# A change to a kernel

A Trainium2 kernel in raw Bass. Each change is traced through the code before it is run; then its result is given, and at the end why.

## The inputs

From the reference program:

~~~python
kernel_name = 'mk_adj_ffn_d1_adj_r2_6c1e4a'
~~~

The reference program's inputs, by name, type and shape:

~~~text
x: float32 [2048, 512]
adj: float32 [2048, 2048]
L0_gnn_W_seq: float32 [512, 512]
L0_gnn_a1: float32 [32]
L0_gnn_a2: float32 [32]
L0_gnn_W_out: float32 [512, 512]
L0_gnn_b_out: float32 [512]
L0_ffn_g1: float32 [512]
L0_ffn_w_qkv: float32 [512, 1536]
L0_ffn_w_o: float32 [512, 512]
L0_ffn_g2: float32 [512]
L0_ffn_w_router: float32 [512, 8]
L0_ffn_w1: float32 [8, 512, 1024]
L0_ffn_w2: float32 [8, 1024, 512]
~~~

## The kernel

This version passes the check below. Parts that the changes do not touch are left out, as marked.

~~~python
from contextlib import ExitStack
import concourse.bass as bass
import numpy as np
from concourse import mybir
F32 = mybir.dt.float32
F32R = mybir.dt.float32r
BF16 = mybir.dt.bfloat16
I32 = mybir.dt.int32
U32 = mybir.dt.uint32
ALU = mybir.AluOpType
ACT = mybir.ActivationFunctionType
AX = mybir.AxisListType.X
ds = bass.ds
P = 128
N, D = 2048, 512
T = N // P
KD = D // P
H, DH = 16, 32
LN_EPS, RMS_EPS = 1e-5, 1e-6
ALPHA = 0.2
BANK = 512
# ... lines 22 to 29 left out
    def sb(self, name, shape, dt=F32):
        return self.ctx.enter_context(self.nc.sbuf_tensor(f"{self.name}_{name}", shape, dt))
# ... lines 32 to 35 left out
        self.eng, self.sem, self.n = eng, sem, 0
# ... lines 37 to 43 left out
def stage_sequence(nc, sem, keep, x, adj, w_seq, a1, a2):
    seq, adjT, s1, s2 = keep["seq"], keep["adjT"], keep["s1"], keep["s2"]
    with Stage(nc, "a") as st:
        X = keep["V"]
# ... lines 48 to 63 left out
        link, sd_ready, ve_ready = sem("a_link"), sem("a_sd_ready"), sem("a_ve_ready")
# ... lines 65 to 71 left out
        ident, ident_b = keep["ident"], keep["ident_b"]
        consts = keep["consts_ready"]
        with nc.Block() as block:
# ... lines 75 to 87 left out
            def _(pool):
# ... lines 89 to 91 left out
                for m in (ident, ident_b):
                    pool.affine_select(out=m[:, :], in_=m[:, :], compare_op=ALU.not_equal, fill=1.0,
                                       base=0, pattern=[[-1, P]], channel_multiplier=1).then_inc(consts, 1)
            @block.scalar
            def _(act):
# ... lines 97 to 102 left out
                def store(t):
                    act.wait_ge(turned[t % 2], t // 2 + 1)
                    act.activation(adjT[:, :, t * P:(t + 1) * P],
                                   ps_a[t % 2][:, :].rearrange("p (j q) -> p j q", q=P),
                                   ACT.Copy).then_inc(stored[t % 2], 1)
# ... lines 108 to 119 left out
            def _(dve):
# ... lines 121 to 132 left out
                for t in range(T):
                    dve.tensor_scalar(X[:, t, :], X[:, t, :], mv[:, t, 0:1], rstd[:, t:t + 1],
                                      ALU.subtract, ALU.mult).then_inc(xn_ready, 1)
                dve.wait_ge(a_in, 32)
                for t in range(T):
# ... lines 138 to 145 left out
                    for n in range(2):
                        dve.tensor_tensor(prod[n][:, :, :], sv, arow[n][:, None, :].to_broadcast([P, H, DH]),
                                          ALU.mult).then_inc(prod_done, 1)
                    for n, s in enumerate((s1, s2)):
                        dve.wait_ge(prod_done, 4 * t + n + 1)
                        dve.tensor_reduce(s[:, t, :], prod[n][:, :, :], AX, ALU.add).then_inc(prod_done, 1)
                    dve.wait_ge(prod_done, 4 * t + 4)
            @block.tensor
            def _(pe):
# ... lines 155 to 164 left out
                def turn(t):
# ... lines 166 to 192 left out
def stage_factors(nc, sem, keep, uac_dram):
    s1, s2, ident = keep["s1"], keep["s2"], keep["ident"]
    fB, fD, bias, Dp = (keep[n] for n in ("B", "D", "bias", "Dp"))
    with Stage(nc, "f") as st:
# ... lines 197 to 200 left out
        M = st.sb("M", [P, H])
# ... lines 202 to 207 left out
        link, pm_ready, pmT, dg_ready, M_full = (sem("f_" + n) for n in ("link", "pm", "pmT", "dg", "M"))
        sv_ready, u_ready, ac_ready, d_ready, exp_done, turned, rows_ready, rows_out = (
            sem("f_" + n) for n in ("sv", "u", "ac", "d", "exp", "turned", "rows", "out"))
        with nc.Block() as block:
            @block.vector
            def _(dve):
                lk = Link(dve, link)
                lk(dve.memset(ones[:, :], 1.0))
                dve.tensor_reduce(pm[:, :], s2[:, :, :].rearrange("p t h -> p h t"), AX, ALU.max).then_inc(pm_ready, 1)
                dve.wait_ge(pmT, 1)
                lk(dve.tensor_reduce(gm[:, :], p0[0:H, 0:P], AX, ALU.max))
                dve.tensor_scalar(dg[:, :], ident[0:H, 0:H], gm[:, :], None, ALU.mult).then_inc(dg_ready, 1)
# ... lines 220 to 222 left out
                dve.sem_inc(sv_ready, 1)
# ... lines 224 to 226 left out
                dve.sem_inc(u_ready, 1)
# ... lines 228 to 230 left out
                dve.sem_inc(ac_ready, 1)
# ... lines 232 to 241 left out
            def _(act):
# ... lines 243 to 246 left out
                act.activation(uac[:, 1:3, :, :], uac[:, 1:3, :, :], ACT.Exp).then_inc(exp_done, 1)
            @block.tensor
            def _(pe):
                pe.wait_ge(pm_ready, 1)
                pe.transpose(p0[0:H, 0:P], pm[:, :], ident[:, :]).then_inc(pmT, 1)
                pe.wait_ge(link, 1)
# ... lines 253 to 255 left out
                for n in range(6):
                    if n == 0:
                        pe.wait_ge(u_ready, 1)
                    if n == 2:
                        pe.wait_ge(exp_done, 1)
# ... lines 261 to 271 left out
def stage_masks(nc, sem, keep, uac_dram, near_dram):
# ... lines 273 to 275 left out
    with Stage(nc, "m") as st:
# ... lines 277 to 280 left out
        R = work[:, :].rearrange("p (t c) -> p t c", t=T)
        U = work[:, 0:2 * BANK].rearrange("p (n i) -> p n i", n=2)
        S = [st.sb(f"S{i}", [P, T, SPLITS, C], BF16) for i in range(2)]
# ... lines 284 to 295 left out
        setup, link = sem("m_setup"), sem("m_link")
# ... lines 297 to 308 left out
        with nc.Block() as block:
            @block.gpsimd
            def _(pool):
                pool.memset(pick[:, :, :], 1.0).then_inc(setup, 1)
                pool.memset(pick3[:, :], 0.0).then_inc(setup, 1)
                pool.memset(dscale[:, :], 0.0).then_inc(setup, 1)
                for r in range(2):
                    pool.memset(den[r][:, :, :], 0.0).then_inc(setup, 1)
                pool.wait_ge(setup, 5)
                pool.affine_select(out=pick[:, :, :], in_=pick[:, :, :], compare_op=ALU.is_ge, fill=0.0, base=0,
                                   pattern=[[-TILE, 4], [0, TILE]], channel_multiplier=1).then_inc(setup, 1)
                for s in range(SPLITS):
                    pool.affine_select(out=pick3[:, :], in_=pick3[:, :], compare_op=ALU.not_equal, fill=1.0,
                                       base=-H * s, pattern=[[-1, H]], channel_multiplier=1).then_inc(setup, 1)
                    pool.wait_ge(setup, 7 + s)
                pool.affine_select(out=pick[:, :, :], in_=pick[:, :, :], compare_op=ALU.is_ge, fill=0.0, base=5,
                                   pattern=[[TILE, 4], [0, TILE]], channel_multiplier=-1).then_inc(setup, 1)
            @block.sync
            def _(sp):
                def row(n, h):
                    return uac_dram[n, h:h + 1, :]
                def load_u(h):
# ... lines 331 to 334 left out
                    sp.dma_start(ub[h % 2][:, :], row(0, h).to_broadcast([P, N])).then_inc(u_in[h % 2], 16)
                def load_scales(h):
                    if h >= 1:
                        sp.wait_ge(h_ready, h)
                    else:
                        sp.wait_ge(setup, 10)
# ... lines 341 to 353 left out
                def store(h):
                    sp.wait_ge(h_ready, h + 1)
                    for c in range(4):
                        sp.dma_start(hT[TILE * (h % 4):TILE * (h % 4 + 1), h // 4, c * BANK:(c + 1) * BANK],
                                     U[c * TILE:(c + 1) * TILE, 0, :]).then_inc(h_sent, 16)
# ... lines 359 to 381 left out
            def _(dve):
# ... lines 383 to 396 left out
                def negate(h):
# ... lines 398 to 400 left out
                    dve.tensor_scalar(den[r][:, :, SPLITS:2 * SPLITS], S[r][:, :, :, 2 * DH + 1], -1.0, None,
                                      ALU.mult).then_inc(s_ready[r], 1)
# ... lines 403 to 416 left out
                def take(h):
# ... lines 418 to 421 left out
                    dve.tensor_tensor(dsum[:, :], dn[h % 2][:, :], dscale[:, :], ALU.mult).then_inc(dsum_ready, 1)
                    lk(dve.tensor_tensor(U[:, :, :], bd[h % 2][:, :].rearrange("p (n i) -> p n i", n=2),
                                         scale[:, :, :], ALU.mult))
                    dve.sem_inc(taken[h % 2], 1)
                    lk(dve.tensor_tensor(U[:, 0, :], U[:, 0, :], U[:, 1, :], ALU.add))
                def divide(h):
# ... lines 428 to 430 left out
                    dve.tensor_tensor(U[:, 0, :], U[:, 0, :], rec[:, :], ALU.mult).then_inc(h_ready, 1)
# ... lines 432 to 434 left out
                def near_scale(c):
# ... lines 436 to 438 left out
                    cut = slice(c * BANK, (c + 1) * BANK)
                    dve.tensor_tensor(crow[0:H, cut], crow[0:H, cut], gbank[c][0:H, :], ALU.mult).then_inc(near_ready, 1)
# ... lines 441 to 447 left out
                dve.wait_ge(setup, 10)
# ... lines 449 to 471 left out
            def _(pe):
# ... lines 473 to 480 left out
                def spread(out, lhs, rhs, c, **flags):
# ... lines 482 to 486 left out
                pe.wait_ge(setup, 10)
# ... lines 488 to 491 left out
                for h in range(H):
# ... lines 493 to 499 left out
                    for j in range(T):
                        n = h * T + j
                        first, last = j == 0, j == T - 1
# ... lines 503 to 521 left out
                    pe.sem_inc(full[r], 1)
                total(H - 1)
def stage_gnn_output(nc, sem, keep, x, w_out, b_out, g1, xe_dram):
    hT, X1, xgT, mv, rstd, ident = (keep[n] for n in ("hT", "X1", "xgT", "mv", "rstd", "ident"))
    with Stage(nc, "o") as st:
# ... lines 527 to 540 left out
        link, full, low_ready, exp_ready, x1_ready = (sem("o_" + n) for n in ("link", "full", "low", "exp", "x1"))
        ve_ready, sd_ready, y_ready, ms_ready, xg_ready, t_full, t_ready = (
            sem("o_" + n) for n in ("ve", "sd", "y", "ms", "xg", "tf", "tr"))
        with nc.Block() as block:
# ... lines 545 to 579 left out
            def _(dve):
                lk = Link(dve, link)
# ... lines 582 to 601 left out
                dve.sem_inc(ve_ready, 1)
                dve.wait_ge(sd_ready, 1)
                root_of_inverse(dve, lk, rstd, sd, ve)
                for t in range(T):
                    dve.tensor_scalar(Y[:, t, :], X1[:, t, :], mv[:, t, 0:1], rstd[:, t:t + 1],
                                      ALU.subtract, ALU.mult).then_inc(y_ready, 1)
                dve.wait_ge(ms_ready, T)
                lk(dve.tensor_scalar(ve[:, :], ms[:, :], 1.0 / D, RMS_EPS, ALU.mult, ALU.add))
                dve.sem_inc(ve_ready, 1)
                dve.wait_ge(sd_ready, 2)
                root_of_inverse(dve, lk, rms, sd, ve)
                for t in range(T):
                    dve.scalar_tensor_tensor(Y[:, t, :], Y[:, t, :], rms[:, t:t + 1], grow[:, :],
                                             ALU.mult, ALU.mult).then_inc(xg_ready, 1)
            @block.tensor
            def _(pe):
# ... lines 618 to 628 left out
                for t in range(T):
# ... lines 630 to 632 left out
                    for k in range(KD):
                        mm = pe.transpose(ps_t[t % 2][:, k * P:(k + 1) * P], Y[:, t, k * P:(k + 1) * P], ident[:, :])
                    mm.then_inc(t_full, 1)
EXPERTS, FFN, TOP, CAP = 8, 1024, 2, 640
ROWS = 3 * DH
NC = N // BANK
def stage_qkv(nc, sem, keep, w_qkv, cos, sin, parts_dram):
    xgT, V = keep["xgT"], keep["V"]
    with Stage(nc, "q") as st:
        W = st.sb("w", [P, KD, 3 * D])
        C, S = st.sb("cos", [P, N]), st.sb("sin", [P, N])
        raw = [st.sb(f"raw{i}", [P, BANK]) for i in range(2)]
        swap = [st.sb(f"swap{i}", [P, BANK]) for i in range(2)]
        turn = [st.sb(f"turn{i}", [P, BANK]) for i in range(2)]
# ... lines 647 to 651 left out
        link, full, v_done, raw_ready, cos_done, parts_ready = (
            sem("q_" + n) for n in ("link", "full", "v", "raw", "cosd", "parts"))
        sent = [sem(f"q_sent{i}") for i in range(2)]
        jobs = [(m, g, c) for m in range(2) for g in range(KD) for c in range(NC)]
        with nc.Block() as block:
            @block.sync
            def _(sp):
# ... lines 659 to 663 left out
                for n, (m, g, c) in enumerate(jobs):
                    sp.wait_ge(parts_ready, n + 1)
                    for z, part in enumerate((hi, lo)):
                        sp.dma_start(parts_dram[2 * m + z, g * P:(g + 1) * P, c * BANK:(c + 1) * BANK],
                                     part[n % 2][:, :].bitcast(F32)).then_inc(sent[n % 2], 16)
# ... lines 669 to 671 left out
            def _(pe):
# ... lines 673 to 680 left out
                for n, (m, g, c) in enumerate(jobs):
# ... lines 682 to 698 left out
                    act.wait_ge(full, T + n + 1)
                    if n >= 2:
                        act.wait_ge(cos_done, n - 1)
                        act.wait_ge(parts_ready, n - 1)
                    act.activation(raw[n % 2][:, :], ps[n % 4][:, :], ACT.Copy).then_inc(raw_ready, 1)
            @block.gpsimd
            def _(pool):
                pool.wait_ge(t_in, 32)
                for n, (m, g, c) in enumerate(jobs):
                    pool.wait_ge(raw_ready, n + 1)
                    if n >= 2:
                        pool.wait_ge(parts_ready, n - 1)
                    pool.tensor_tensor(turn[n % 2][:, :], raw[n % 2][:, :], C[:, c * BANK:(c + 1) * BANK],
                                       ALU.mult).then_inc(cos_done, 1)
            @block.vector
            def _(dve):
                lk = Link(dve, link)
                dve.wait_ge(t_in, 32)
                for n, (m, g, c) in enumerate(jobs):
                    r = n % 2
                    dve.wait_ge(raw_ready, n + 1)
                    lk(dve.stream_shuffle(swap[r][:, :], raw[r][:, :], [d ^ 1 for d in range(32)]))
                    lk(dve.tensor_tensor(swap[r][:, :], swap[r][:, :], S[:, c * BANK:(c + 1) * BANK], ALU.mult))
                    dve.wait_ge(cos_done, n + 1)
                    lk(dve.tensor_tensor(swap[r][:, :], swap[r][:, :], turn[r][:, :], ALU.add))
                    if n >= 2:
                        dve.wait_ge(sent[r], 32 * (n // 2))
                    lk(dve.tensor_copy(hi[r][:, :], swap[r][:, :]))
                    dve.tensor_tensor(lo[r][:, :], swap[r][:, :], hi[r][:, :].bitcast(F32), ALU.subtract).then_inc(parts_ready, 1)
def stage_attention(nc, sem, keep, parts_dram, o_dram):
    V, ident, ident_b = keep["V"], keep["ident"], keep["ident_b"]
    SCALE = float(DH) ** -0.5
    BIG = -1e30
    STEPS = []
    for c in range(NC):
# ... lines 734 to 748 stand in the diff
        Q = [[st.sb(f"Q{r}{hh}", [P, N], F32R) for hh in range(2)] for r in range(2)]
        K = [[st.sb(f"K{r}{hh}", [P, N], F32R) for hh in range(2)] for r in range(2)]
        v = [st.sb(f"v{r}", [P, T, 2, DH]) for r in range(2)]
        E = [[st.sb(f"E{s}{hh}", [P, 2, BANK]) for hh in range(2)] for s in range(2)]
# ... lines 753 to 764 stand in the diff
        v_free = [sem(f"t_v_free{r}") for r in range(2)]
# ... lines 766 to 808 stand in the diff
                main(LAST, 0, (LAST, 1))
                main(LAST, 1, None)
                for i in range(2):
                    sp.wait_ge(o_sent[i], 32 + 32 * (H // 2) * NC // 2)
            @block.gpsimd
            def _(pool):
                pool.memset(triq[:, :], 0.0).then_inc(setup, 1)
                pool.memset(trik[:, 0:P], BIG).then_inc(setup, 1)
                pool.memset(trik[:, P:2 * P], 0.0).then_inc(setup, 1)
                pool.memset(ones[:, :], 1.0).then_inc(setup, 1)
                pool.wait_ge(setup, 8)
                pool.affine_select(out=triq[:, :], in_=triq[:, :], compare_op=ALU.is_ge, fill=BIG,
                                   base=0, pattern=[[-1, P]], channel_multiplier=1).then_inc(setup, 1)
                pool.affine_select(out=trik[:, P:2 * P], in_=trik[:, P:2 * P], compare_op=ALU.is_ge, fill=BIG,
                                   base=0, pattern=[[1, P]], channel_multiplier=-1).then_inc(setup, 1)
                for r in range(2):
                    pool.sem_inc(v_free[r], 1)
                with pool.Fori(0, H // 4) as j:
                    for r in range(2):
                        pool.wait_ge(v_free[r], j + 1)
                        col = (j * 4 + 2 * r) * DH
                        pool.tensor_copy(v[r][:, :, :, :].rearrange("p t h d -> p t (h d)"),
                                         V[:, :, ds(col, 2 * DH)]).then_inc(v_in[r], 1)
            @block.scalar
            def _(act):
                for hh in range(2):
                    act.sem_inc(exp_done[hh], 1)
                def main(j, r):
                    base = j * (2 * NS) + r * NS
                    for s, (c, kt, off, w) in enumerate(STEPS):
                        for hh in range(2):
                            act.wait_ge(s_full[hh], base + s + 1)
                            act.wait_ge(pv_done, base + s + 1)
                            act.activation(E[s % 2][hh][:, :, 0:w],
                                           ps_s[hh][:, :].rearrange("p (b n) -> p b n", b=2)[:, :, 0:w],
                                           ACT.Exp, scale=SCALE).then_inc(exp_done[hh], 1)
                with act.Fori(0, H // 4) as j:
                    for r in range(2):
                        main(j, r)
            @block.vector
            def _(dve):
                lk = Link(dve, link)
                for r in range(2):
# ... lines 852 to 858 stand in the diff
                def copy(j, r, c):
                    i = c % 2
# ... lines 861 to 894 stand in the diff
                    main(j, 1, (j + 1, 0))
                lk.restart()
                main(LAST, 0, (LAST, 1))
                main(LAST, 1, None)
# ... lines 899 to 923 stand in the diff
                    for b in range(2):
                        o = b * BANK
                        mm = pe.matmul(ps_s[hh][:, o:o + w], K[r][hh][0:K1, (kt + b) * P:(kt + b + 1) * P],
                                       Q[r][hh][0:K1, q0:q0 + w], start=True, stop=not diag)
                        if diag and b == 0:
                            mm = pe.matmul(ps_s[hh][:, o:o + P], ident_b[:, :], trik[:, P:2 * P], start=False, stop=True)
                        if diag and b == 1:
                            mm = pe.matmul(ps_s[hh][:, o:o + 2 * P], ident_b[:, :], trik[:, :], start=False, stop=True)
                    mm.then_inc(s_full[hh], 1)
# ... lines 933 to 944 stand in the diff
                            mm = pe.matmul(ps_o[c % 2][g:g + DH, off:off + w], lhs, E[s % 2][hh][:, b, 0:w],
                                           start=(kt + b == 0), stop=(kt + b == 4 * c + 3))
# ... lines 947 to 979 stand in the diff
                main(LAST, 0, (LAST, 1))
                main(LAST, 1, None)
def stage_router(nc, sem, keep, w_o, g2, w_router, o_dram, rec_dram, res_dram):
    X1, Z, mv, rstd, prob, ident = (keep[n] for n in ("X1", "Z", "mv", "rstd", "prob", "ident"))
    with Stage(nc, "r") as st:
        W, Wr = st.sb("w", [P, KD, D]), st.sb("wr", [P, KD, EXPERTS])
        oT = st.sb("oT", [P, KD, N])
        share = st.sb("share", [P, H * N // P])
        by = [st.sb(f"by{c}", [P, KD, BANK]) for c in range(2)]
        grow = st.sb("grow", [P, D])
        y0 = [st.sb(f"y0{i}", [P, D]) for i in range(2)]
        square = st.sb("square", [P, D])
        zT = [st.sb(f"zT{i}", [P, KD, P]) for i in range(2)]
        ms, ve, sd, rms = (st.sb(n, [P, T]) for n in ("ms", "ve", "sd", "rms"))
        lg = st.sb("lg", [P, T, EXPERTS])
        top, total = st.sb("top", [P, T, 1]), st.sb("total", [P, T, 1])
        ps = [st.ps(f"p{i}", [P, BANK]) for i in range(4)]
        ps_t = [st.ps(f"t{i}", [P, BANK]) for i in range(2)]
        ps_l = st.ps("l", [P, BANK])
        o_in = [sem(f"r_o_in{c}") for c in range(NC)]
        by_in = [sem(f"r_by_in{c}") for c in range(2)]
        den_in, share_ready, share_out, o_ready = (sem("r_" + n) for n in ("den_in", "share", "share_out", "o_ready"))
        w_in, link, full, y_ready, ms_ready, ve_ready, sd_ready, z_ready, zT_full, zT_ready = (
            sem("r_" + n) for n in ("w_in", "link", "full", "y", "ms", "ve", "sd", "z", "zTf", "zTr"))
        lg_full, res_ready, res_out, shifted, exp_done = (sem("r_" + n) for n in ("lg", "res", "res_out", "shift", "exp"))
        with nc.Block() as block:
            @block.sync
            def _(sp):
                ov = o_dram.rearrange("(h d) n -> h d n", d=DH + 1)
                sp.dma_start(share[:, :], ov[:, DH, :].rearrange("h (b q) -> h b q", b=P // H)).then_inc(den_in, 16)
                ok = ov.rearrange("(k g) d n -> g d k n", k=KD)
                for c in range(NC):
                    for g in range(P // DH):
                        sp.dma_start(oT[g * DH:(g + 1) * DH, :, c * BANK:(c + 1) * BANK],
                                     ok[g, 0:DH, :, c * BANK:(c + 1) * BANK]).then_inc(o_in[c], 16)
# ... lines 1015 to 1023 left out
            def _(pool):
                pool.wait_ge(share_ready, 1)
                pool.dma_start(rec_dram.rearrange("h (b q) -> (h b) q", b=P // H), share[:, :]).then_inc(share_out, 16)
                pool.wait_ge(share_out, 16)
                rv = rec_dram.rearrange("(k g) n -> g k n", k=KD)
                for c in range(NC):
                    if c >= 2:
                        pool.wait_ge(o_ready, c - 1)
                    for g in range(P // DH):
                        pool.dma_start(by[c % 2][g * DH:(g + 1) * DH, :, :],
                                       rv[g, :, c * BANK:(c + 1) * BANK].partition_broadcast(DH)).then_inc(by_in[c % 2], 16)
# ... lines 1035 to 1038 left out
            def _(pe):
# ... lines 1040 to 1055 left out
                for t in range(T):
# ... lines 1057 to 1059 left out
                    for k in range(KD):
                        mm = pe.transpose(ps_t[t % 2][:, k * P:(k + 1) * P], Z[:, t, k * P:(k + 1) * P], ident[:, :])
# ... lines 1062 to 1066 left out
            def _(act):
# ... lines 1068 to 1081 left out
                act.activation(lg[:, :, :], lg[:, :, :], ACT.Exp).then_inc(exp_done, 1)
            @block.vector
            def _(dve):
                lk = Link(dve, link)
                dve.wait_ge(den_in, 16)
                dve.reciprocal(share[:, :], share[:, :]).then_inc(share_ready, 1)
                for t in range(T):
                    if t % 4 == 0:
                        c = t // 4
                        dve.wait_ge(o_in[c], 16 * (P // DH))
                        dve.wait_ge(by_in[c % 2], 16 * (P // DH) * (c // 2 + 1))
                        part = oT[:, :, c * BANK:(c + 1) * BANK]
                        dve.tensor_tensor(part, part, by[c % 2][:, :, :], ALU.mult).then_inc(o_ready, 1)
                    lk(dve.tensor_scalar(y0[t % 2][:, :], X1[:, t, :], mv[:, t, 0:1], rstd[:, t:t + 1],
                                         ALU.subtract, ALU.mult))
# ... lines 1097 to 1099 left out
                lk(dve.tensor_scalar(ve[:, :], ms[:, :], 1.0 / D, RMS_EPS, ALU.mult, ALU.add))
                dve.sem_inc(ve_ready, 1)
# ... lines 1102 to 1104 left out
                for t in range(T):
                    dve.wait_ge(res_ready, t + 1)
                    dve.scalar_tensor_tensor(Z[:, t, :], Z[:, t, :], rms[:, t:t + 1], grow[:, :],
                                             ALU.mult, ALU.mult).then_inc(z_ready, 1)
                dve.wait_ge(lg_full, T)
                pl = ps_l[:, 0:T * EXPERTS].rearrange("p (t e) -> p t e", e=EXPERTS)
                lk(dve.tensor_reduce(top[:, :, :], pl, AX, ALU.max))
                lk(dve.tensor_tensor(lg[:, :, :], pl, top[:, :, :].to_broadcast([P, T, EXPERTS]), ALU.subtract))
                dve.sem_inc(shifted, 1)
                dve.wait_ge(exp_done, 1)
                lk(dve.tensor_reduce(total[:, :, :], lg[:, :, :], AX, ALU.add))
                lk(dve.reciprocal(total[:, :, :], total[:, :, :]))
                lk(dve.tensor_tensor(prob[:, :, :], lg[:, :, :], total[:, :, :].to_broadcast([P, T, EXPERTS]), ALU.mult))
FAR = 1 << 20
def stage_slots(nc, sem, keep, xe_dram):
    Z, prob, gate, place = (keep[n] for n in ("Z", "prob", "gate", "place"))
    E = EXPERTS
    with Stage(nc, "s") as st:
# ... lines 1123 to 1128 left out
        more = st.sb("more", [P, E], I32)
        room = st.sb("room", [P, E])
        first = st.sb("first", [P, E])
        onesb, before = st.sb("onesb", [P, P], BF16), st.sb("before", [P, P], BF16)
# ... lines 1133 to 1135 left out
        index = st.sb("index", [P, 2, T], U32)
        ps_c = st.ps("c", [P, BANK])
        ps_p = st.ps("p", [P, BANK])
        setup, link, hit_ready, counted, kept_ready, placed, index_ready, scattered = (
            sem("s_" + n) for n in ("setup", "link", "hit", "counted", "kept", "placed", "index", "scattered"))
        BITS = list(range(29, -1, -1))
        flat = lambda a: a[:, :, :].rearrange("p t e -> p (t e)")
        with nc.Block() as block:
            @block.gpsimd
            def _(pool):
                pool.memset(lower[:, :, :], 1.0).then_inc(setup, 1)
                pool.memset(onesb[:, :], 1.0).then_inc(setup, 1)
                pool.memset(before[:, :], 1.0).then_inc(setup, 1)
                for e in range(E):
                    pool.memset(first[:, e:e + 1], float(e * CAP)).then_inc(setup, 1)
                pool.wait_ge(setup, 3 + E)
                pool.affine_select(out=lower[:, :, :], in_=lower[:, :, :], compare_op=ALU.is_gt, fill=0.0,
                                   base=0, pattern=[[1, E], [-1, E]], channel_multiplier=0).then_inc(setup, 1)
                pool.affine_select(out=before[:, :], in_=before[:, :], compare_op=ALU.is_gt, fill=0.0,
                                   base=0, pattern=[[1, P]], channel_multiplier=-1).then_inc(setup, 1)
                for c in range(TOP):
                    pool.wait_ge(index_ready, c + 1)
                    for t in range(T):
                        pool.indirect_dma_start(out=xe_dram, out_offset=bass.IndirectOffsetOnAxis(ap=index[:, c, t:t + 1], axis=0),
# ... lines 1160 to 1163 left out
            def _(dve):
                lk = Link(dve, link)
                dve.wait_ge(setup, 5 + E)
                mine = prob[:, :, :, None].to_broadcast([P, T, E, E])
                other = prob[:, :, None, :].to_broadcast([P, T, E, E])
                dve.tensor_tensor(above[:, :, :, :], other, mine, ALU.is_gt)
                lk(dve.tensor_tensor(equal[:, :, :, :], other, mine, ALU.is_equal))
                lk(dve.tensor_tensor(equal[:, :, :, :], equal[:, :, :, :],
                                     lower[:, None, :, :].to_broadcast([P, T, E, E]), ALU.mult))
                lk(dve.tensor_tensor(above[:, :, :, :], above[:, :, :, :], equal[:, :, :, :], ALU.add))
                lk(dve.tensor_reduce(rank[:, :, :], above[:, :, :, :], AX, ALU.add))
                lk(dve.tensor_scalar(sel[:, :, :], rank[:, :, :], TOP - 0.5, None, ALU.is_lt))
                lk(dve.tensor_tensor(G[:, :, :], prob[:, :, :], sel[:, :, :], ALU.mult))
                lk(dve.memset(thr[:, :], 0))
                for n, bit in enumerate(BITS):
# ... lines 1179 to 1182 left out
                    lk(dve.tensor_reduce(room[:, :], ps_c[:, 0:T * E].rearrange("p (t e) -> p e t", e=E), AX, ALU.add))
                    lk(dve.tensor_scalar(more[:, :], room[:, :], CAP - 0.5, None, ALU.is_gt))
                    lk(dve.copy_predicated(thr[:, :], more[:, :], cand[:, :]))
# ... lines 1186 to 1189 left out
                dve.sem_inc(hit_ready, 1)
                lk(dve.tensor_tensor(tie[:, :, :], tie[:, :, :], sel[:, :, :], ALU.mult))
                lk(dve.tensor_copy(keptb[:, :, :], tie[:, :, :]))
                dve.sem_inc(kept_ready, 1)
                dve.wait_ge(counted, len(BITS) + 1)
                lk(dve.tensor_reduce(room[:, :], ps_c[:, 0:T * E].rearrange("p (t e) -> p e t", e=E), AX, ALU.add))
# ... lines 1196 to 1202 left out
                dve.sem_inc(kept_ready, 1)
# ... lines 1204 to 1206 left out
                for c in range(TOP):
# ... lines 1208 to 1218 left out
                    dve.sem_inc(index_ready, 1)
            @block.tensor
            def _(pe):
                pe.wait_ge(setup, 5 + E)
# ... lines 1223 to 1235 left out
HC = CAP // 2
def stage_experts(nc, sem, keep, w1, w2, xe_dram, ye_dram):
    ident = keep["ident"]
    with Stage(nc, "e") as st:
# ... lines 1240 to 1260 left out
        with nc.Block() as block:
            @block.sync
            def _(sp):
                def load(e, first=False):
                    if not first:
                        sp.wait_ge(w1_ready, e * 4)
                    sp.dma_start(w1r[:, :, :], w1[ds(e, 1), :, :].rearrange("e (k p) f -> p (e k) f", p=P)).then_inc(w1_in, 16)
                    if not first:
                        sp.wait_ge(x_full, e * ST)
                    sp.dma_start(xe[:, :, :], xe_dram[ds(e * CAP, CAP), :].rearrange("(s p) d -> p s d", p=P)).then_inc(xe_in, 16)
                    if not first:
                        sp.wait_ge(w2_ready, e * 4)
                    sp.dma_start(w2r[:, :, :], w2[ds(e, 1), :, :].rearrange("e (f p) d -> p (e f) d", p=P)).then_inc(w2_in, 16)
# ... lines 1274 to 1277 left out
            def _(pool):
                with pool.Fori(0, EXPERTS) as e:
                    for s in range(ST):
                        pool.wait_ge(y_ready, e * ST + s + 1)
                        pool.dma_start(ye_dram[ds(e * CAP + s * P, P), :], ye[s % 2][:, :]).then_inc(y_sent[s % 2], 16)
                        pool.wait_ge(y_sent[s % 2], e * (16 * (3 if s % 2 == 0 else 2)) + 16 * (s // 2 + 1))
            def split_plan(eng, which, e, n, high):
                raw, parts, cut, arrived, used, hs, rs = (
                    (w1r, w1s, w1c, w1_in, w1_used, w1_high, w1_ready) if which == 1 else
                    (w2r, w2s, w2c, w2_in, w2_used, w2_high, w2_ready))
                if high:
# ... lines 1289 to 1291 left out
                    eng.activation(cut(parts[0], n), cut(raw, n), ACT.Copy).then_inc(hs, 1)
# ... lines 1293 to 1318 left out
            def _(dve):
                def inputs(e):
                    for n in range(4):
                        split_plan(dve, 1, e, n, False)
                    for s in range(ST):
                        dve.wait_ge(x_high, e * ST + s + 1)
                        cut = xT[0][:, :, s * P:(s + 1) * P]
# ... lines 1326 to 1328 left out
                def hidden(e):
                    for n in range(HN):
# ... lines 1331 to 1334 left out
                        cut = slice(half * HC, (half + 1) * HC)
                        dve.scalar_tensor_tensor(hT[1][:, f, cut], ps_h[n % 4][:, 0:HC], 0.0,
                                                 hT[0][:, f, cut].bitcast(F32), ALU.max, ALU.subtract).then_inc(h_ready, 1)
# ... lines 1338 to 1356 left out
            def _(pe):
                pe.sem_inc(w1_used, 1)
                pe.sem_inc(w2_used, 1)
                def turn(e, first=False):
# ... lines 1361 to 1369 left out
                def hidden(e, first=False):
# ... lines 1371 to 1388 left out
                    pe.sem_inc(w1_used, 1)
                def outputs(e, first=False):
# ... lines 1391 to 1405 left out
                    pe.sem_inc(w2_used, 1)
# ... lines 1407 to 1416 left out
def stage_combine(nc, sem, keep, res_dram, ye_dram, out):
    gate, place = keep["gate"], keep["place"]
    R = 4
    with Stage(nc, "c") as st:
        base = st.sb("base", [P, T, D])
        part = [[st.sb(f"part{i}{c}", [P, D]) for c in range(TOP)] for i in range(R)]
        base_in = [sem(f"c_base_in{i}") for i in range(4)]
        got = [sem(f"c_got{i}") for i in range(R)]
        link, used, done, sent = (sem("c_" + n) for n in ("link", "used", "done", "sent"))
        rv = res_dram.rearrange("(t p) d -> p t d", p=P)
        ov = out.rearrange("(t p) d -> p t d", p=P)
        with nc.Block() as block:
            @block.sync
            def _(sp):
                for c in range(4):
                    sp.dma_start(base[:, 4 * c:4 * c + 4, :], rv[:, 4 * c:4 * c + 4, :]).then_inc(base_in[c], 16)
                for t in range(0, T, 2):
                    sp.wait_ge(done, t + 2)
                    sp.dma_start(ov[:, t:t + 2, :], base[:, t:t + 2, :]).then_inc(sent, 16)
# ... lines 1436 to 1446 left out
            def _(dve):
                lk = Link(dve, link)
                for t in range(T):
# ... lines 1450 to 1455 left out
                    dve.sem_inc(used, 1)
                    dve.sem_inc(done, 1)
# ... lines 1458 to 1464 left out
def program(nc, ins, outs, scratch, upto=99):
    sems = {}
    ctx = ExitStack()
    with ctx:
        def sem(name):
            if name not in sems:
                sems[name] = nc.alloc_semaphore(name=name)
            return sems[name]
        def recycle():
            nc.clear_and_free_semaphores(list(sems.values()))
# ... lines 1475 to 1478 left out
            keep["ident"], keep["ident_b"] = whole.sb("ident", [P, P]), whole.sb("ident_b", [P, P], BF16)
# ... lines 1480 to 1529 left out
~~~

## The check

Each version is built for the chip and then run in the instruction-level simulator with its race detector on. The run must end, and the outputs must be finite and agree with the reference within bounds. A version can fail by a data race, a semaphore race, a deadlock, NaN or inf, wrong values, a read of memory that it has not written, or a refusal by the build. The simulator fills memory that was never written with NaN and refuses most reads of bytes that still belong to an earlier tile.

## Change 1, to the kernel above

~~~diff
--- before.py
+++ after.py
@@ -734,15 +734,41 @@
         STEPS += [(c, kt, 0, BANK) for kt in range(0, 4 * c, 2)]
         STEPS += [(c, 4 * c, 0, BANK), (c, 4 * c + 2, 2 * P, 2 * P)]
     NS = len(STEPS)
+    BEGIN = {c: min(s for s in range(NS) if STEPS[s][0] == c) for c in range(NC)}
     END = {c: max(s for s in range(NS) if STEPS[s][0] == c) for c in range(NC)}
-    PIECES = [(hh, t, ch, BANK if ch < t // 4 else (t % 4 + 1) * P)
-              for hh in range(2) for t in range(T) for ch in range(t // 4 + 1)]
-    NP = len(PIECES)
-    FROM, TO = 3, 16
-    share = [0] * NS
-    for p in range(NP):
-        share[FROM + p * (TO - FROM) // NP] += 1
-    GAPS = 4
+    def pieces(c):
+        return [(hh, t, ch, BANK if ch < t // 4 else (t % 4 + 1) * P)
+                for hh in range(2) for t in range(4 * c, 4 * c + 4) for ch in range(c + 1)]
+    ENTRIES, LATE = [], 2
+    for c in range(NC):
+        mine = [("piece", p) for p in pieces(c)]
+        if c:
+            mine.insert(LATE, ("turn", c - 1))
+        ENTRIES += mine
+    ENTRIES.append(("turn", NC - 1))
+    NE = len(ENTRIES)
+    LAST_OF = {c: max(i for i, (kind, p) in enumerate(ENTRIES) if kind == "piece" and p[1] // 4 == c) for c in range(NC)}
+    TURN = {c: ENTRIES.index(("turn", c)) for c in range(NC)}
+    ahead = LAST_OF[1] + 1 + 20 + 1
+    spread = [[0, 0, 0] for _ in range(NS)]
+    left = NE - ahead - 1
+    for s in range(9):
+        for g, n in enumerate((1, 1, 2)):
+            more = 1 if ENTRIES[ahead + sum(map(sum, spread))][0] == "turn" else 0
+            spread[s][g] = n + more
+    assert sum(map(sum, spread)) == left, (left, spread)
+    OWN = [list(x) for x in spread]
+    OWN[9][2] = 1
+    NEXT = [[0, 0, 0] for _ in range(NS)]
+    NEXT[9][2] = 2
+    NEXT[10] = [2, 2, 2]
+    at = 8
+    for s in range(11, NS):
+        for g, n in enumerate((1, 1, 2)):
+            more = 1 if any(e[0] == "turn" for e in ENTRIES[at:at + n]) else 0
+            NEXT[s][g] = n + more
+            at += n + more
+    assert at == ahead, (at, ahead)
     K1 = ROWS + 1
     OUT = DH + 1
     with Stage(nc, "t") as st:
@@ -753,12 +779,13 @@
         ones = st.sb("ones", [P, DH])
         triq, trik = st.sb("triq", [P, P], BF16), st.sb("trik", [P, 2 * P], BF16)
         rm = st.sb("rm", [P, 2, T, NC])
-        m = st.sb("m", [P, 2 * T])
-        mT = st.sb("mT", [2 * T, P], F32R)
+        m = st.sb("m", [P, 2, 4])
+        mT = st.sb("mT", [8, P], F32R)
         out = [st.sb(f"out{i}", [P, BANK]) for i in range(2)]
         ps_s = [st.ps(f"s{hh}", [P, 2 * BANK]) for hh in range(2)]
         ps_o = [st.ps(f"o{i}", [P, BANK]) for i in range(2)]
         ps_m = [st.ps(f"m{i}", [P, BANK]) for i in range(2)]
+        first_in = [sem(f"t_first_in{c}") for c in range(NC)]
         stack_in = [sem(f"t_stack_in{r}") for r in range(2)]
         stack_free = [sem(f"t_stack_free{r}") for r in range(2)]
         v_in = [sem(f"t_v_in{r}") for r in range(2)]
@@ -766,43 +793,57 @@
         m_in = [sem(f"t_m_in{r}") for r in range(2)]
         s_full = [sem(f"t_s_full{hh}") for hh in range(2)]
         exp_done = [sem(f"t_exp{hh}") for hh in range(2)]
-        pv_done, o_copied, piece_full, piece_read, m_ready, mT_full, mT_ready, setup, link = (
-            sem("t_" + n) for n in ("pv", "o_copied", "pf", "pr", "m_ready", "mTf", "mTr", "setup", "link"))
+        pv_done, o_copied, entry_full, entry_read, m_ready, mT_ready, setup, link = (
+            sem("t_" + n) for n in ("pv", "o_copied", "ef", "er", "m_ready", "mTr", "setup", "link"))
         o_sent = [sem(f"t_o_sent{i}") for i in range(2)]
         LAST = H // 4 - 1
         with nc.Block() as block:
             @block.sync
             def _(sp):
-                def load(j, r):
+                def stacks(j, r):
                     for hh in range(2):
                         row = (j * 4 + 2 * r + hh) * DH
                         for dst, order in ((Q[r][hh], (0, 0, 1)), (K[r][hh], (2, 3, 2))):
                             for b, part in enumerate(order):
-                                sp.dma_start(dst[b * DH:(b + 1) * DH, :].bitcast(F32),
-                                             parts_dram[part, ds(row, DH), :]).then_inc(stack_in[r], 16)
+                                yield dst[b * DH:(b + 1) * DH, :].bitcast(F32), parts_dram[part, ds(row, DH), :]
+                def load(j, r):
+                    for dst, src in stacks(j, r):
+                        sp.dma_start(dst, src).then_inc(stack_in[r], 16)
+                def load_first():
+                    for c in range(NC):
+                        for dst, src in stacks(0, 0):
+                            cut = slice(c * BANK, (c + 1) * BANK)
+                            sp.dma_start(dst[:, cut], src[:, cut]).then_inc(first_in[c], 16)
                 def store(j, r, c):
                     sp.wait_ge(o_copied, j * 2 * NC + r * NC + c + 3)
                     for hh in range(2):
                         row = (j * 4 + 2 * r + hh) * OUT
                         sp.dma_start(o_dram[ds(row, OUT), c * BANK:(c + 1) * BANK],
                                      out[c % 2][64 * hh:64 * hh + OUT, :]).then_inc(o_sent[c % 2], 16)
-                def maxima(j, r):
-                    sp.wait_ge(mT_ready, j * 2 + r + 1)
+                def maxima(j, r, c):
+                    sp.wait_ge(mT_ready, j * (2 * NC) + r * NC + c + 1)
                     for hh in range(2):
-                        sp.dma_start(Q[r][hh][ROWS:K1, :].bitcast(F32).rearrange("p (t q) -> p t q", t=T),
-                                     mT[hh * T:(hh + 1) * T, :].bitcast(F32)).then_inc(m_in[r], 16)
+                        sp.dma_start(Q[r][hh][ROWS:K1, c * BANK:(c + 1) * BANK].bitcast(F32)
+                                     .rearrange("p (t q) -> p t q", t=4),
+                                     mT[4 * hh:4 * hh + 4, :].bitcast(F32)).then_inc(m_in[r], 16)
                 def main(j, r, following):
-                    for c in range(NC):
-                        if c == NC - 1:
-                            if following is not None:
-                                maxima(*following)
-                            if j is not LAST:
-                                sp.wait_ge(stack_free[r], j + 1)
-                                load(j + 1, r)
-                        store(j, r, c)
-                load(0, 0)
+                    maxima(j, r, 2)
+                    store(j, r, 0)
+                    store(j, r, 1)
+                    maxima(j, r, 3)
+                    if following is not None:
+                        maxima(*following, 0)
+                    store(j, r, 2)
+                    if following is not None:
+                        maxima(*following, 1)
+                    if j is not LAST:
+                        sp.wait_ge(stack_free[r], j + 1)
+                        load(j + 1, r)
+                    store(j, r, 3)
+                load_first()
+                maxima(0, 0, 0)
+                maxima(0, 0, 1)
                 load(0, 1)
-                maxima(0, 0)
                 with sp.Fori(0, LAST) as j:
                     main(j, 0, (j, 1))
                     main(j, 1, (j + 1, 0))
@@ -852,7 +893,7 @@
                     for hh in range(2):
                         dve.memset(K[r][hh][ROWS:K1, :].bitcast(F32), 1.0).then_inc(setup, 1)
                 lk(dve.memset(rm[:, :, :, :], -3e38))
-                dve.sem_inc(piece_read, 2)
+                dve.sem_inc(entry_read, 2)
                 dve.sem_inc(o_copied, 2)
                 for i in range(2):
                     dve.sem_inc(o_sent[i], 32)
@@ -861,34 +902,44 @@
                     dve.wait_ge(pv_done, j * (2 * NS) + r * NS + END[c] + 3)
                     dve.wait_ge(o_sent[i], j * (32 * NC) + r * (16 * NC) + (c // 2) * 32 + 32)
                     dve.tensor_copy(out[i][:, :], ps_o[i][:, :]).then_inc(o_copied, 1)
-                def piece(j, r, p):
-                    hh, t, ch, w = PIECES[p]
-                    dve.wait_ge(piece_full, j * (2 * NP) + r * NP + p + 1)
-                    dve.tensor_reduce(rm[:, hh, t, ch:ch + 1], ps_m[p % 2][:, 0:w], AX, ALU.max).then_inc(piece_read, 1)
-                def maxima(j, r, first=False):
-                    dve.wait_ge(piece_read, j * (2 * NP) + r * NP + NP + 2)
-                    lk(dve.tensor_reduce(m[:, :], rm[:, :, :, :].rearrange("p h t c -> p (h t) c"), AX, ALU.max))
-                    lk(dve.tensor_scalar(m[:, :], m[:, :], -1.0, None, ALU.mult))
-                    dve.sem_inc(m_ready, 1)
-                    dve.wait_ge(mT_full, j * 2 + r + 1)
-                    if not first:
-                        dve.wait_ge(m_in[1 - r], (j * 32 + 32) if r else (j * 32))
-                    lk(dve.tensor_copy(mT[:, :], ps_m[0][0:2 * T, 0:P]))
-                    dve.sem_inc(mT_ready, 1)
+                def entry(j, r, i, first=False):
+                    kind, what = ENTRIES[i]
+                    dve.wait_ge(entry_full, j * (2 * NE) + r * NE + i + 1)
+                    if kind == "turn":
+                        c = what
+                        if c >= 1:
+                            dve.wait_ge(m_in[r], j * (32 * NC) + 32 * c)
+                        elif r == 1:
+                            dve.wait_ge(m_in[0], j * (32 * NC) + 32 * NC)
+                        elif not first:
+                            dve.wait_ge(m_in[1], j * (32 * NC))
+                        lk(dve.tensor_copy(mT[:, :], ps_m[i % 2][0:8, 0:P]))
+                        dve.sem_inc(mT_ready, 1)
+                        dve.sem_inc(entry_read, 1)
+                        return
+                    hh, t, ch, w = what
+                    dve.tensor_reduce(rm[:, hh, t, ch:ch + 1], ps_m[i % 2][:, 0:w], AX, ALU.max).then_inc(entry_read, 1)
+                    c = t // 4
+                    if i == LAST_OF[c]:
+                        dve.wait_ge(entry_read, j * (2 * NE) + r * NE + i + 3)
+                        lk(dve.tensor_reduce(m[:, :, :], rm[:, :, 4 * c:4 * c + 4, 0:c + 1], AX, ALU.max))
+                        lk(dve.tensor_scalar(m[:, :, :], m[:, :, :], -1.0, None, ALU.mult))
+                        dve.sem_inc(m_ready, 1)
                 def main(j, r, following):
-                    p = 0
+                    own, coming = ahead, 0
                     for s, (c, kt, off, w) in enumerate(STEPS):
-                        if following is not None:
-                            for _ in range(share[s]):
-                                piece(*following, p)
-                                p += 1
-                            if s == TO:
-                                maxima(*following)
-                        if s == END[c]:
-                            copy(j, r, c)
-                for p in range(NP):
-                    piece(0, 0, p)
-                maxima(0, 0, first=True)
+                        for g in range(3):
+                            if g == 2 and s == END[c]:
+                                copy(j, r, c)
+                            for _ in range(OWN[s][g]):
+                                entry(j, r, own)
+                                own += 1
+                            if following is not None:
+                                for _ in range(NEXT[s][g]):
+                                    entry(*following, coming)
+                                    coming += 1
+                for i in range(ahead):
+                    entry(0, 0, i, first=True)
                 with dve.Fori(0, LAST) as j:
                     lk.restart()
                     main(j, 0, (j, 1))
@@ -899,25 +950,31 @@
             @block.tensor
             def _(pe):
                 pe.sem_inc(pv_done, 2)
-                def piece(j, r, p):
-                    hh, t, ch, w = PIECES[p]
-                    if p == 0:
-                        pe.wait_ge(stack_in[r], j * 192 + 192)
-                    pe.wait_ge(piece_read, j * (2 * NP) + r * NP + p + 1)
+                def entry(j, r, i, first=False):
+                    kind, what = ENTRIES[i]
+                    if kind == "turn":
+                        pe.wait_ge(m_ready, j * (2 * NC) + r * NC + what + 1)
+                        pe.wait_ge(entry_read, j * (2 * NE) + r * NE + i + 1)
+                        pe.transpose(ps_m[i % 2][0:8, 0:P], m[:, :, :].rearrange("p h t -> p (h t)"),
+                                     ident[:, :]).then_inc(entry_full, 1)
+                        return
+                    hh, t, ch, w = what
+                    if first and i == (0 if t < 4 else LAST_OF[t // 4 - 1] + 1):
+                        pe.wait_ge(first_in[t // 4], 192)
+                    if not first and i == 0:
+                        pe.wait_ge(stack_in[r], j * 192 + (192 if r else 0))
+                    pe.wait_ge(entry_read, j * (2 * NE) + r * NE + i + 1)
                     diag = ch == t // 4
-                    mm = pe.matmul(ps_m[p % 2][:, 0:w], Q[r][hh][0:ROWS, t * P:(t + 1) * P],
+                    mm = pe.matmul(ps_m[i % 2][:, 0:w], Q[r][hh][0:ROWS, t * P:(t + 1) * P],
                                    K[r][hh][0:ROWS, ch * BANK:ch * BANK + w], start=True, stop=not diag)
                     if diag:
-                        mm = pe.matmul(ps_m[p % 2][:, w - P:w], ident_b[:, :], triq[:, :], start=False, stop=True)
-                    mm.then_inc(piece_full, 1)
-                def maxima(j, r):
-                    pe.wait_ge(m_ready, j * 2 + r + 1)
-                    pe.transpose(ps_m[0][0:2 * T, 0:P], m[:, :], ident[:, :]).then_inc(mT_full, 1)
+                        mm = pe.matmul(ps_m[i % 2][:, w - P:w], ident_b[:, :], triq[:, :], start=False, stop=True)
+                    mm.then_inc(entry_full, 1)
                 def scores(j, r, s, hh):
                     c, kt, off, w = STEPS[s]
                     base = j * (2 * NS) + r * NS
-                    if s == 0 and hh == 0:
-                        pe.wait_ge(m_in[r], j * 32 + 32)
+                    if s == BEGIN[c] and hh == 0:
+                        pe.wait_ge(m_in[r], j * (32 * NC) + 32 * (c + 1))
                     pe.wait_ge(exp_done[hh], base + s + 1)
                     q0 = c * BANK + off
                     diag = kt >= 4 * c
@@ -933,12 +990,13 @@
                 def values(j, r, s, b):
                     c, kt, off, w = STEPS[s]
                     base = j * (2 * NS) + r * NS
-                    if s == 0:
+                    if s == 0 and b == 0:
                         pe.wait_ge(v_in[r], j + 1)
                     if kt + b == 0:
                         pe.wait_ge(o_copied, j * (2 * NC) + r * NC + c + 1)
-                    for hh in range(2):
-                        pe.wait_ge(exp_done[hh], base + s + 2)
+                    if b == 0:
+                        for hh in range(2):
+                            pe.wait_ge(exp_done[hh], base + s + 2)
                     for hh in range(2):
                         for z, lhs in enumerate((v[r][:, kt + b, hh, :], ones[:, :])):
                             g = 64 * hh + DH * z
@@ -947,33 +1005,35 @@
                     if b == 1:
                         mm.then_inc(pv_done, 1)
                 def main(j, r, following):
-                    p = 0
+                    own, coming = ahead, 0
                     for s in range(NS):
                         if s == NS - 1:
                             for hh in range(2):
                                 pe.wait_ge(s_full[hh], j * (2 * NS) + r * NS + NS)
                             pe.sem_inc(stack_free[r], 1)
-                        n = share[s] if following is not None else 0
-                        for gap in range(GAPS):
-                            if gap >= 2:
-                                values(j, r, s, gap - 2)
-                            elif s + 1 < NS:
-                                scores(j, r, s + 1, gap)
-                            elif following is not None:
-                                scores(*following, 0, gap)
-                            for _ in range((n + gap) // GAPS):
-                                piece(*following, p)
-                                p += 1
-                        if following is not None and s == TO:
-                            maxima(*following)
+                        for g in range(3):
+                            if g < 2 and s + 1 < NS:
+                                scores(j, r, s + 1, g)
+                            elif g < 2 and following is not None:
+                                scores(*following, 0, g)
+                            if g == 2:
+                                for b in range(2):
+                                    values(j, r, s, b)
+                            for _ in range(OWN[s][g]):
+                                entry(j, r, own)
+                                own += 1
+                            if following is not None:
+                                for _ in range(NEXT[s][g]):
+                                    entry(*following, coming)
+                                    coming += 1
                     pe.wait_ge(pv_done, j * (2 * NS) + r * NS + NS + 2)
                     pe.sem_inc(v_free[r], 1)
                 pe.wait_ge(setup, 10)
-                for p in range(NP):
-                    piece(0, 0, p)
-                maxima(0, 0)
+                for i in range(ahead):
+                    entry(0, 0, i, first=True)
                 for hh in range(2):
                     scores(0, 0, 0, hh)
+                pe.wait_ge(first_in[NC - 1], 192)
                 with pe.Fori(0, LAST) as j:
                     main(j, 0, (j, 1))
                     main(j, 1, (j + 1, 0))
~~~

### Trace

1. The hunks in order.
- Plan: PIECES, share and GAPS go; BEGIN, ENTRIES, LAST_OF, TURN, ahead, OWN and NEXT arrive with asserts.
- Buffers: `m` becomes [P,2,4], `mT` becomes [8,P]. Semaphores `first_in[c]` are new, `entry_full`/`entry_read` replace the piece pair, `mT_full` goes.
- Sync: `load_first`, `maxima` per chunk c, a new order in `main`.
- Vector: `entry` with "turn" and piece kinds, `copy` at g == 2.
- Tensor: the same entries, score waits at BEGIN, `values` waits only at b == 0, three gaps per step.

2. Plan by hand. STEPS per c are 2, 4, 6, 8, so NS = 20, BEGIN = 0, 2, 6, 12 and END = 1, 5, 11, 19. Pieces per c are 8, 16, 24, 32. Entries: 0-7; 8-24 with turn 0 at 10; 25-49 with turn 1 at 27; 50-82 with turn 2 at 52; turn 3 at 83. NE = 84, LAST_OF = 7, 24, 49, 82, `ahead` = 46, `left` = 37.

3. Do the asserts hold? spread: s=0 takes 46, 47, 48-49; s=1 takes 50, 51, then sees the turn at 52 and takes 52-54; s=2 starts at 55; s=8 takes 79, 80, 81-82. The sum is 37. OWN[9][2] takes 83. NEXT: 0-1 at s=9, 2-7 at s=10; s=11 takes 8, 9, 10-12; s=12 to 14 reach 25; s=15 takes 25, 26, 27-29; s=16 to 19 reach 46. Both asserts hold, and own entries end before coming ones begin, since both engines run OWN before NEXT in one gap.

4. PSUM rotation. PE entry i waits `entry_read` >= base+i+1 with an initial 2, so entry i-2 has been read. NE is even, so `i % 2` keeps its parity from stack to stack. A turn uses the same slot and the same count. Could a turn's `dve.sem_inc(entry_read, 1)` stand in for an unfinished reduce i-1? The increment follows `lk(dve.tensor_copy(mT...))`, and the Trainium skill's PSUM page calls the Vector queue strict FIFO. Link's body is left out, but its use ahead of `sem_inc` elsewhere has the same form. Banks: 4 for ps_s, 2 for ps_o, 2 for ps_m, eight in all.

5. Is `m` safe? The reduce at LAST_OF[c] waits `entry_read` >= base+i+3, which is 2 plus entries 0..i, so every rm column is complete. It reads rm[:, :, 4c:4c+4, 0:c+1], shape [P,2,4,c+1], into [P,2,4]. Those columns are exactly the ones the pieces of c write. The overwrite at 24 follows the Vector wait on turn 0 (entry 10); 49 follows 27; 82 follows 52; the next stack's 7 (s=10) follows 83 (s=9). Every transpose has therefore finished reading `m`.

6. Shapes of the turn: m as [P,8] transposes to [8,P]; rows are 4*hh + (t-4c). The DMA takes mT[4hh:4hh+4] to Q row 96, columns c*512 onward, split 4 by 128. Query order agrees. The operands are fp32 with the fp32 `ident`, and the output is PSUM.

7. `mT` reuse. Turn c >= 1 waits m_in[r] >= j*128+32c, so chunks 0..c-1 have landed. Turn 0 with r=1 waits m_in[0] >= j*128+128; with r=0 it waits m_in[1] >= j*128, with j already advanced. Each chunk adds 2*16 = 32. Can two chunks share a count in flight? No: chunk c+1 cannot be copied, hence cannot be issued, before chunk c's full count, so the DMA page's warning about a shared semaphore is met.

8. Score waits. `if s == BEGIN[c] and hh == 0` wants 32(c+1). Step 2 is issued at s=1 and needs turn 1, already in the first 46. Step 6 is issued at s=5; turn 2 is at s=1. Step 12 is issued at s=11; turn 3 is at s=9. The following stack's step 0 is issued at s=19; its turn 0 was at s=11. All come early enough.

9. Could Sync block this? Its order is maxima 2 (s=1), store 0 (copy at s=1), store 1 (s=5), maxima 3 (s=9), following maxima 0 (s=11 g2), store 2 (s=11), following maxima 1 (s=15), stack_free (s=19), load, store 3. The Vector order at s=1 is copy and then turn 2, while Sync first waits for turn 2. The copy of chunk 0 waits only for `o_sent[0]` from earlier stores, already issued. At s=11 following turn 0 wants m_in of chunk 3, issued before it. No cycle forms.

10. PE against Vector at an END step: PE does gaps 0 and 1, then both values, then entries. Vector does gaps 0 and 1, then the copy waiting `pv_done` END+3, then entries. At s=1 that is 4 = 2+2, reached by values(1, b=1) before PE needs further reads. For step 19 it is 22, also reached. Turn waits on `m_ready` are 10 against 7, 27 against 24, 52 against 49 and 83 against 82; each reduction precedes on Vector with no need of the turn.

11. First loads. `first_in[c]` gets 12 DMAs, 192. PE waits at i=0, 8, 25 (t=0, 4, 8). Pieces of c read K chunks up to c only. Chunk 3 is first read at entry 50; `pe.wait_ge(first_in[NC - 1], 192)` stands before the loop. stack_in[0] then counts j*192 and stack_in[1] j*192+192, as the wait says. For (0,1), load(0,1) is issued before main.

12. Overwriting stacks. load(j+1, r) waits stack_free, raised at s=19 after `s_full` NS. Own pieces ended by s=8, and the TensorE page has matmuls completing in program order, so no reader of rows 0:96 remains. Row 96: chunk DMAs 2 and 3 of the current stack land while scores read chunks 0 and 1 and pieces read rows 0:ROWS; the bytes are disjoint. Row 96's readers from the previous use of that stack precede the turn's transpose on PE, and the chain entry_full, mT_ready orders the DMA after them.

13. `values`: the waits at b == 0 cover b == 1, which follows on the same queue. The o_copied wait at kt+b == 0 falls at b=0. ACT's E reuse via `pv_done` and the scores' `exp_done` waits keep their counts.

14. The tail: main(LAST, 1, None) skips NEXT and following maxima, yet runs OWN 46..83, so maxima 2 and 3 on Sync are met. The final o_sent total is unchanged. `lk.restart` sits where it sat; its body is left out.

15. Weighing. Counts, asserts, parity and cross-engine order all close. The riskiest new access is the partial write of Q row 96 while the same stack's scores run, closed by `pe.wait_ge(m_in[r], j * (32 * NC) + 32 * (c + 1))` at each BEGIN. The remaining doubt is how the race check treats the mix of completion and sequencer increments on `entry_read`. The forecast is a pass.

Verdict before the run: it passes the check (chance of passing: 86 in 100).

### Result

The version passed the check. It also gave the right result on a Trainium2 chip.

## Why change 1 passed

A near version failed with a data race:

~~~text
RaceCondition: Single-core race (core 0)
READ(t_Q00) without proper synchronization with prior op WRITE(t_Q00) that updates t_first_in3 to 16, but this READ only waited on t_first_in3 >= 0 since its last clear or decrement (1 increments before that are not counted). The prior op is SDMA packets on HWDGE queue of SP (qSPDynamicHW) engines 0,1,2,3,4,5,6,7,8,9,10,11,12,13,14,15 (#394 on engine 0).
Prior Instruction I-15567 :  SP DMACopy out=[dt.float32@t_Q00_set+1536:[[2048, 32], [1, 512]]] in=[dt.float32@scratch_parts_set+1536:[[2048, 32], [1, 512]]] queue=qSPDynamicHW mode=Copy oob_is_err=True cce_op=AluOpType.bypass single_packet=False ant_dge_precooked=True  update:S[t_first_in3]+=16
[cut]
~~~

From that version to this one:

~~~diff
--- before.py
+++ after.py
@@ -1034,4 +1034,5 @@
                 for hh in range(2):
                     scores(0, 0, 0, hh)
+                pe.wait_ge(first_in[NC - 1], 192)
                 with pe.Fori(0, LAST) as j:
                     main(j, 0, (j, 1))
~~~

The change splits the first load of stack (0, 0) by chunk: `first_in[c]` gets 12 DMAs, 192. Pieces of chunk c need only chunks up to c. The prologue issues entries 0 to 45 and waits at 0, 8 and 25, for chunks 0, 1 and 2. Chunk 3 (columns 1536 to 2047) is first needed at entry 50, in step 1 of the first `main`. There `first` is false, and the only load wait inside `entry` sits at `i == 0`. So `pe.wait_ge(first_in[NC - 1], 192)` before the loop alone orders the chunk 3 load before its readers.

The near version lacks just that line. Its message names a write of `t_Q00` at offset 1536, width 512, counted on `t_first_in3`, and a read that waited on `>= 0`. The reader is likely the entry 50 matmul; the message does not print it.

The rule comes from the DMA page of the Trainium skill and from the message: data has landed only at the full completion count, and a reader on another engine must be ordered after that, here by PE's own wait. Later stacks use `stack_in[r]`: `j * 192` for r = 0, because `load_first` counts elsewhere, and `j * 192 + 192` for r = 1.

Row 96 is guarded apart, by the `m_in[r]` wait of `32 * (c + 1)` at each BEGIN.

The trace in hindsight. The forecast was right. Step 11 decided it: it places the first chunk 3 piece at entry 50 and names the wait before the loop. Recounted: NE 84, `ahead` 46, `left` 37, LAST_OF 7, 24, 49, 82, turns at 10, 27, 52, 83, eight PSUM banks. Step 12 slips on one detail: turn 3 runs at s=9, so the chunk 3 DMA lands while scores read chunk 2, not chunks 0 and 1. The bytes are still disjoint, so its conclusion stands. Step 9 says that the copy of chunk 0 waits only for `o_sent[0]`; it also waits for `pv_done`, which step 10 covers. The other steps hold. Step 15 ranked row 96 as riskiest, though the near version broke at the access of step 11. Steps 4 and 14 rested on the left-out body of Link. The pass settles, for the checker, step 15's doubt about completion and sequencer increments mixed on `entry_read`; the chip run gave the right result.

To carry over. When one load is split into chunks with a semaphore each and the work is split between a prologue and a loop, find for each chunk its first reader and the full-count wait before it, above all for the chunk that the prologue never reads.
